# A change to a kernel

A Trainium2 kernel in Tile for eight cores. Each change is traced through the code before it is run; then its result is given, and at the end why.

## The inputs

From the reference program:

~~~python
kernel_name = 'mk_flamingo_gated_d1_seqx_r2_c3399b'
~~~

The reference program's inputs, by name, type and shape, before any split over the cores:

~~~text
x: bfloat16 [4, 1024, 1024]
ctx_2048: bfloat16 [4, 1024, 1024]
g_xattn: bfloat16 [1]
g_ffn: bfloat16 [1]
L0_xattn_Wq: bfloat16 [1024, 1024]
L0_xattn_bq: bfloat16 [1024]
L0_xattn_Wk: bfloat16 [1024, 1024]
L0_xattn_bk: bfloat16 [1024]
L0_xattn_Wv: bfloat16 [1024, 1024]
L0_xattn_bv: bfloat16 [1024]
L0_xattn_Wo: bfloat16 [1024, 1024]
L0_xattn_bo: bfloat16 [1024]
L0_ffn_w_gate: bfloat16 [1024, 64]
L0_ffn_w_shared_up: bfloat16 [1024, 512]
L0_ffn_w_shared_down: bfloat16 [256, 1024]
L0_ffn_w_up: bfloat16 [64, 1024, 256]
L0_ffn_w_down: bfloat16 [64, 128, 1024]
~~~

## The kernel

This version passes the check below. Parts that the changes do not touch are left out, as marked.

~~~python
from contextlib import ExitStack
import numpy as np
import ml_dtypes
import concourse.tile as tile
from concourse import mybir, bass
from concourse.mybir import DependencyInfo, DependencyClass, DependencyReason
from concourse.libnrt import PhysicalAddress, get_dma_mask_from_physical, logical_to_physical_core_id
from concourse.kernels.custom_comms.operand import DstId, remote_transfer
GROUPS = [list(range(8))]
F16 = mybir.dt.float16
BF = mybir.dt.bfloat16
F32 = mybir.dt.float32
I32 = mybir.dt.int32
U32 = mybir.dt.uint32
ACT = mybir.ActivationFunctionType
ALU = mybir.AluOpType
AX = mybir.AxisListType
CAP = 512.0
NX = 2
XL = 4
NA = (1, 1)
def input_shard_spec():
    s = (None, ("core_b", "hbm"), None)
    w = (("core_a", "core_b", "hbm"), None)
    e = (("core_b", "hbm"), None, None)
    return {"x": s, "ctx_2048": s, "L0_xattn_Wq": w, "L0_xattn_Wv": w, "L0_xattn_Wo": w,
            "L0_ffn_w_up": e, "L0_ffn_w_down": e}
def sends(tc, cc, sem, items):
    for arm in tc.SwitchCoreId([mybir.EngineType.Pool], n=128):
        r = arm.logical % 8
        base = arm.logical - r
        ps = arm.pa.phys
        for dst_rank, src, dst, *own in items(r):
            pd = logical_to_physical_core_id(base + dst_rank, arm.node_id_4, trn_type="TRN2")
            pa = PhysicalAddress.from_phys(pd)
            m = get_dma_mask_from_physical(ps, pd)
            cc.remote_dma_fused([remote_transfer(dst_ids=[DstId(rid=pa.rid, pnc=pa.pnc)], dma_engine_mask=m,
                                                 remote_sem=(own[0] if own else sem).sem, src=src, dst=dst)])
def kernel(tc, ins, outs):
# ... lines 40 to 42 left out
    V, S, G, P = nc.vector, nc.scalar, nc.gpsimd, nc.tensor
    out = outs[0]
    pid = nc.partition_id()
    SQ = nc.sync
# ... lines 47 to 78 left out
    vd = nc.dram_tensor("vd", [512, 1024], F16)
    rec = [[nc.dram_tensor(f"rec{h}{q}", [8, 128, 1024], BF) for q in range(2)] for h in range(2)]
    xD = [nc.dram_tensor(f"xD{h}", [1024, 1024], F16) for h in range(2)]
    acc = [[nc.dram_tensor(f"acc{h}{a}", [1024 + 128, 1024], F16) for a in range(NA[h])] for h in range(2)]
    st = ExitStack()
    with st:
        cst = st.enter_context(tc.sbuf_pool(name="cst", bufs=1))
        ps = st.enter_context(tc.psum_pool(name="ps", bufs=1))
        stg = cst.tile([128, 8192], F16, name="stg")
        big = cst.tile([128, 4 * 8192], BF, name="big")
        xn2 = [cst.tile([128, 2, 1024], F16, name=f"xn2{h}") for h in range(2)]
        xB = [cst.tile([128, 8, 256], F16, name=f"xB{h}") for h in range(2)]
        mine = [cst.tile([128, 8, 32], F32, name=f"mine{h}") for h in range(2)]
        RTs = [cst.tile([128, 8, 2, 16], F32, name=f"RTs{h}") for h in range(2)]
        idbf = cst.tile([128, 128], BF, name="idbf")
        SQ.dma_start(out=idbf[:], in_=t_idbf[:])
        last = {}
        k16 = cst.tile([128, 1560], F16, name="k16")
# ... lines 97 to 100 left out
        kf = cst.tile([128, 1], F32, name="kf")
        def mm():
            return ps.tile([128, 512], F32, name="pm", tag="mm", bufs=2)
        ev = [0]
        def evac(o, i):
            ev[0] += 1
            if ev[0] % 2:
                V.tensor_copy(o, i)
            else:
                S.copy(o, i)
        rt = st.enter_context(tc.sbuf_pool(name="rt", bufs=1))
        x2 = [cst.tile([128, 2, 1024], F32, name=f"x2{h}") for h in range(2)]
        xn2T = [cst.tile([128, 8, 256], F16, name=f"xn2T{h}") for h in range(2)]
        st.enter_context(tc.manual_schedule(engines={mybir.EngineType.SP}))
        with tc.collective(replica_groups=GROUPS, shared_outs=[big[:]] + [m[:] for m in mine] + [xB[0][:], xB[1][:], xn2[0][:]] +
# ... lines 116 to 120 left out
            V2 = qkv.tile([128, 64, 128], F16, name="V2")
            Qa = qkv.tile([128, 64, 128], F16, name="Qa")
            Ka = qkv.tile([128, 64, 128], F16, name="Ka")
# ... lines 124 to 130 left out
            xg2 = cst.tile([128, 1024], F16, name="xg2")
# ... lines 132 to 134 left out
            bvo = pj.tile([128, 2, 1024], BF, name="bvo")
            bvb, bob = bvo[:, 0], bvo[:, 1]
            nat = pj.tile([128, 2, 1024], F16, name="nat")
            natn = [0]
            def natb():
                natn[0] += 1
                return nat[:, natn[0] % 2]
# ... lines 142 to 147 left out
            def load_in(t, name, h):
                SQ.dma_start(out=t, in_=ins[name][bass.ds(qn + 2 * h, 1)].rearrange("n (p b) c -> p (n b) c", b=2))
            names = ("L0_xattn_Wk", "L0_xattn_Wv", "L0_xattn_Wq", "L0_xattn_Wo")
            bqk = cst.tile([16, 128], BF, name="bqk")
# ... lines 152 to 164 left out
            def wtr(dst, src, eng=None):
                tt = ps.tile([128, 8, 128], BF, name="tt", tag="tr", bufs=2)
                for c in range(8):
                    P.transpose(tt[:, c], src[:, c * 128:c * 128 + 128], idbf[:])
                (evac if eng is None else V.tensor_copy)(dst, tt[:].rearrange("p c o -> p (c o)"))
            def wshare(i):
                wtr(wown[i], wns[i], V)
                dst = big[:, i * 8192:(i + 1) * 8192].rearrange("p (r f) -> p r f", r=8)
                cc.remote_dma_broadcast_einops(dst, wown[i], remote_sem=sm_w[i], repeat="R p f -> S p R f")
                cc.wait_inc(sm_w[i], 16, acquire=[dst])
            wv = [big[:, i * 8192:(i + 1) * 8192].rearrange("p (o c m) -> p o c m", o=8, c=8) for i in range(4)]
            gtmp = cst.tile([128, 2], BF, name="gtmp")
# ... lines 177 to 181 left out
            tg = cst.tile([128, 2], F32, name="tg")
# ... lines 183 to 188 left out
            bqkf = cst.tile([128, 2, 8], F32, name="bqkf")
            def bias_t():
                bp = ps.tile([128, 16], BF, name="bp", tag="tr", bufs=2)
                P.transpose(bp[:], bqk[:], idbf[0:16, 0:16])
                V.tensor_copy(bqkf[:].rearrange("p a o -> p (a o)"), bp[:])
            def behind(inst, prev):
                i = inst.ins
                p = prev.ins
                tc.add_manual_dep(i, p.name, DependencyInfo(DependencyClass.NoSync, DependencyReason.DATA))
            def layernorm(xin, xout, pool, after=None):
                stt = pool.tile([128, 2, 6], F32, name="stt", tag="stt", bufs=2)
                mv = pool.tile([128, 2], F32, name="mv", tag="mv", bufs=2)
# ... lines 201 to 205 left out
                rs = pool.tile([128, 1], F32, name="rs", tag="rs", bufs=2)
# ... lines 207 to 211 left out
            def prep_c(h):
                for b in range(2):
                    t2 = ps.tile([128, 8, 128], BF, name="t2", tag="tr", bufs=2)
                    for c in range(8):
                        P.transpose(t2[:, c], ct[h][:, b, c * 128:c * 128 + 128], idbf[:])
                    evac(cT[h][:, :, b * 128:b * 128 + 128], t2[:])
            def prep_x(h):
                xT[h] = xB[h]
                for b in range(2):
                    xn = natb()
                    layernorm(xt[h][:, b], xn, pj, last["qk"])
                    yield
                    t1 = ps.tile([128, 8, 128], F16, name="t1", tag="tr", bufs=2)
                    for c in range(8):
                        P.transpose(t1[:, c], xn[:, c * 128:c * 128 + 128], id16)
                    evac(xT[h][:, :, b * 128:b * 128 + 128], t1[:])
                for b in range(2):
                    V.scalar_tensor_tensor(x2[h][:, b], bob, tg[:, 0:1], xt[h][:, b], op0=ALU.mult, op1=ALU.add)
# ... lines 230 to 245 left out
            def proj(h):
                yield from proj_k(h)
                yield from proj_v(h)
                yield from proj_q(h)
            def proj_k(h, pre=None):
                yield from proj_qk(Ka, wv[0], cT[h], 1, h * 256, 256, pre)
# ... lines 252 to 264 left out
            def proj_q(h):
                yield from proj_qk(Qa, wv[2], xT[h][:], 0, h * 256, 256)
            def zero():
                zt = pj.tile([128, 256], F16, name="zt", tag="zt", bufs=1)
                V.tensor_scalar(zt[:], k16[:, 0:256], 1e9, None, op0=ALU.is_gt)
                for h in range(2):
                    for i in range(9):
                        for a in acc[h]:
                            SQ.dma_start(out=a[i * 128:i * 128 + 128, :].rearrange("p (a c) -> p a c", a=4), in_=zt[:].unsqueeze(1).to_broadcast([128, 4, 256]))
                            yield
            aTs = []
            def attn_max(h):
                for b in range(2):
                    g0 = h * 32 + b * 16
                    nmax = pj.tile([128, 16], F32, name="nmax", tag="nmax", bufs=2)
                    for q in range(4):
                        pm = ps.tile([128, 4, 128], F32, name="psc", tag="sc", bufs=2)
                        for j in range(4):
                            g = g0 + q * 4 + j
                            P.matmul(pm[:, j], Qa[0:72, g], Ka[0:72, g], start=True, stop=True)
                        V.tensor_reduce(nmax[:, q * 4:q * 4 + 4], pm[:], axis=AX.X, op=ALU.max, negate=True)
                        yield
                    nm16 = pj.tile([128, 16], F16, name="nm16", tag="nm16", bufs=2)
                    V.tensor_scalar(nm16[:], nmax[:], 1.0 / 64, None, op0=ALU.mult)
                    tm = ps.tile([16, 128], F16, name="tm", tag="tr", bufs=2)
                    P.transpose(tm[:], nm16[:], id16)
                    nmT = pj.tile([16, 128], F16, name="nmT", tag="nmT", bufs=2)
                    V.tensor_copy(nmT[:], tm[:])
                    SQ.dma_start(out=Qa[72:73, g0:g0 + 16, :], in_=nmT[:])
            def attn(h):
                aT = xB[h]
                aTs.append(aT)
                def scores(q):
                    pm = ps.tile([128, 4, 128], F32, name="psc", tag="sc", bufs=2)
                    for j in range(4):
                        g = h * 32 + q * 4 + j
                        P.matmul(pm[:, j], Ka[0:73, g], Qa[0:73, g], start=True, stop=True)
                    pt = pj.tile([128, 4, 128], F16, name="pt", tag="pt", bufs=2)
                    S.activation(pt[:], pm[:], ACT.Exp)
                    return pt
                def values(q, pt):
                    pv = ps.tile([128, 4, 128], F32, name="pv", tag="pv", bufs=2)
                    for j in range(4):
                        g = h * 32 + q * 4 + j
                        P.matmul(pv[:, j], V2[:, g], pt[:, j], start=True, stop=True)
                    rl = pj.tile([64, 512], F32, name="rl", tag="rl", bufs=2)
                    S.activation(rl[:], pv[64:128].rearrange("p j m -> p (j m)"), ACT.Ln)
                    S.activation(rl[:], rl[:], ACT.Exp, scale=-1.0)
                    for od in range(2):
                        a = pv[0:64].rearrange("p j (t h) -> p (j t) h", h=16)[:, :, od::2].rearrange("p n h -> p h n")
                        r_ = rl[:].rearrange("p (n h) -> p n h", h=16)[:, :, od::2].rearrange("p n h -> p h n")
                        V.tensor_tensor(aT[od * 64:od * 64 + 64, :, q * 32:q * 32 + 32], a, r_, op=ALU.mult)
# ... lines 317 to 323 left out
            def wo_ln2(h):
                aT = aTs[h]
                for b in range(2):
# ... lines 327 to 334 left out
                    t1 = ps.tile([128, 8, 128], F16, name="t1", tag="tr", bufs=2)
# ... lines 336 to 339 left out
            def gate(h):
                for b in range(2):
                    pg = ps.tile([128, 64], F32, name="pg", tag="sc", bufs=2)
                    for c in range(8):
                        P.matmul(pg[:], xn2T[h][:, c, b * 128:b * 128 + 128], wg[:, c], start=c == 0, stop=c == 7)
                    s = cst.tile([128, 64], F32, name="s", tag="s", bufs=2)
                    V.tensor_scalar(s[:], pg[:], -80.0, None, op0=ALU.max)
                    S.activation(s[:], s[:], ACT.Exp, scale=-1.0)
                    V.tensor_scalar(s[:], s[:], 1.0, None, op0=ALU.add)
                    V.reciprocal(s[:], s[:])
                    m8 = cst.tile([128, 8], F32, name="m8", tag="m8", bufs=2)
                    V.max(m8[:], s[:])
                    sm = cst.tile([128, 1], F32, name="sm", tag="sm", bufs=2)
                    V.tensor_reduce(sm[:], m8[:, 0:6], axis=AX.X, op=ALU.add)
                    V.reciprocal(sm[:], sm[:])
                    V.memset(m8[:, 6:8], -1.0)
                    rp = cst.tile([128, 64], F32, name="rp", tag="rp", bufs=2)
                    V.match_replace(rp[:], m8[:], s[:], -2.0)
                    V.tensor_scalar(rp[:], rp[:], 0.0, None, op0=ALU.is_lt)
                    V.tensor_scalar(s[:], s[:], sm[:], 1e-30, op0=ALU.mult, op1=ALU.max)
                    for s2 in range(2):
                        V.tensor_tensor(RTs[h][:, s2 * 4:s2 * 4 + 4, b, :], s[:].rearrange("p (q e) -> p q e", q=4),
                                        rp[:].rearrange("p (q e) -> p q e", q=4), op=ALU.mult)
            qr = pid % 4
            base = [cst.tile([128, 16], F32, name=f"base{h}") for h in range(2)]
            def exchange(h):
                exch_w(h)
                exch_x(h)
            def exch_w(h):
                cc.remote_dma_broadcast_einops(mine[h][:], RTs[h][:].rearrange("p s b e -> p s (b e)"), remote_sem=sm_rt[h],
                                               rearrange="R p S f -> S p R f")
                cc.wait_inc(sm_rt[h], 16, acquire=[mine[h][:]])
            def exch_x(h):
                SQ.dma_start(out=xD[h][bass.ds(qr * 256, 256), :].rearrange("(p b) c -> p (b c)", b=2), in_=xn2[h][:].rearrange("p b c -> p (b c)"))
                def items(r):
                    dst = xD[h][(r % 4) * 256:(r % 4) * 256 + 256, :].rearrange("(p b) c -> p (b c)", b=2)
                    return [(r ^ k, xn2[h][:].rearrange("p b c -> p (b c)"), dst) for k in (1, 2, 3)]
                sends(tc, cc, sm_x[h], items)
                cc.wait_inc(sm_x[h], 48, acquire=[xD[h][:]])
            def swiglu(o, g, v, n):
                e1 = rt.tile([128, 256], F32, name="e1", tag="e1", bufs=2)
                e = e1[:, 0:n]
                V.tensor_scalar(e, g, -80.0, None, op0=ALU.max)
                S.activation(e, e, ACT.Exp, scale=-1.0)
                S.activation(e, e, ACT.Ln, bias=1.0)
                S.activation(e, e, ACT.Exp, scale=-1.0)
                V.tensor_tensor(e, e, g, op=ALU.mult)
                V.tensor_tensor(o, e, v, op=ALU.mult)
            def shared(h):
                hT = cst.tile([128, 2, 256], F16, name="hT", tag="hT", bufs=1)
# ... lines 390 to 404 left out
            RR = [None, None]
            wfb = [cst.tile([128, 128], F16, name=f"wfb{h}") for h in range(2)]
            ovf = cst.tile([128, 5], F32, name="ovf")
            ovi = cst.tile([128, 5], I32, name="ovi")
            fo_ = [cst.tile([128, 2, 16], F32, name=f"fo_{h}") for h in range(2)]
            xc = [cst.tile([128, 16], F32, name=f"xc{h}") for h in range(2)]
            def more_tiles(h, n, wu, wd, xa, xT_, ya):
                ct_ = rt.tile([128, 1], F32, name="ct_", tag="ct_", bufs=1)
                V.memset(ct_[:], float(NX))
                with tc.For_i(0, n, 1):
                    V.tensor_scalar(ct_[:], ct_[:], 1.0, None, op0=ALU.add)
                    mx = rt.tile([128, 16], F32, name="mx", tag="mx", bufs=1)
                    V.tensor_scalar(mx[:], xc[h][:], ct_[:], None, op0=ALU.is_equal)
                    t_ = rt.tile([128, 3, 16], F32, name="t_", tag="t_", bufs=1)
                    V.tensor_tensor(t_[:, 0:2], fo_[h][:], mx[:].unsqueeze(1).to_broadcast([128, 2, 16]), op=ALU.mult)
                    V.tensor_tensor(t_[:, 2], mx[:], iota, op=ALU.mult)
                    r3 = rt.tile([128, 3], F32, name="r3x", tag="r3x", bufs=1)
                    V.tensor_reduce(r3[:], t_[:], axis=AX.X, op=ALU.add)
                    ix = rt.tile([128, 3], I32, name="ix", tag="ix", bufs=1)
                    gx = rt.tile([128, 2], U32, name="gx", tag="gx", bufs=1)
                    V.tensor_copy(ix[:, 0:1], r3[:, 2:3])
                    V.tensor_scalar(gx[:, 0:1], r3[:, 0:1], -1.0, 0.0, op0=ALU.add, op1=ALU.max)
                    zz = rt.tile([128, 1], F32, name="zz", tag="zz", bufs=1)
                    V.tensor_scalar(zz[:], r3[:, 0:1], 0.0, kf[:, 0:1], op0=ALU.is_equal, op1=ALU.mult)
# ... lines 429 to 433 left out
                    tp = ps.tile([128, 8, 128], F16, name="tp", tag="tr", bufs=2)
# ... lines 435 to 441 left out
                    hh = rt.tile([128, 128], F16, name="hf", tag="hf", bufs=1)
                    swiglu(hh[:], pu[:, 0:128], pu[:, 128:256], 128)
                    for hf in range(2):
                        pd = ps.tile([128, 512], F32, name="pd", tag="pv", bufs=2)
# ... lines 446 to 463 left out
            def dense_rest(wu, wd, xa, xT_, ya):
                    with tc.For_i(0, 64, 1) as it:
# ... lines 466 to 468 left out
                        for h in range(2):
# ... lines 470 to 472 left out
                            wc = rt.tile([128, 2], F16, name="wc", tag="wc", bufs=1)
                            wcf = rt.tile([128, 2], F32, name="wcf", tag="wcf", bufs=1)
                            SQ.dma_start(out=wc[:], in_=wfb[h][:].rearrange("p (q b e) -> p q b e", b=2, e=16)[:, bass.ds(q, 1), :, bass.ds(e, 1)].rearrange("p q b e -> p (q b e)"))
                            V.tensor_copy(wcf[:], wc[:])
                            for b in range(2):
                                tp = ps.tile([128, 8, 128], F16, name="tp", tag="tr", bufs=2)
# ... lines 479 to 485 left out
                                hh = rt.tile([128, 128], F16, name="hf", tag="hf", bufs=1)
                                swiglu(hh[:], pu[:, 0:128], pu[:, 128:256], 128)
                                for hf in range(2):
                                    pd = ps.tile([128, 512], F32, name="pd", tag="pv", bufs=2)
# ... lines 490 to 493 left out
            def route(h):
                T = {}
                m3 = mine[h][:]
                mq = rt.tile([128, 4, 2, 16], F32, name="mq", tag="mq", bufs=1)
# ... lines 498 to 500 left out
                mk = rt.tile([128, 4, 2, 16], F16, name="mk", tag="mk", bufs=1)
                V.tensor_scalar(mk[:], mq[:], 0.0, None, op0=ALU.is_gt)
                ma = rt.tile([128, 8, 2, 16], F16, name="ma", tag="ma", bufs=1)
                V.tensor_scalar(ma[:].rearrange("p r b e -> p r (b e)"), m3, 0.0, None, op0=ALU.is_gt)
                yield
                pc = ps.tile([128, 16, 16], F32, name="pc", tag="sc", bufs=2)
                P.matmul(pc[:].rearrange("p k e -> p (k e)"), ones, ma[:].rearrange("p r b e -> p (r b e)"), start=True, stop=True)
                cl = rt.tile([128, 2, 16], F32, name="cl", tag="cl", bufs=1)
# ... lines 509 to 512 left out
                bs = rt.tile([128, 16], F32, name="bs", tag="bs", bufs=1)
                V.scalar_tensor_tensor(bs[:], cl[:, 0], flg[:, 0:1], base[h][:], op0=ALU.mult, op1=ALU.add)
                nq = rt.tile([128, 16], F32, name="nq", tag="nq", bufs=1)
                V.tensor_scalar(nq[:], cl[:, 0], flg[:, 1:2], None, op0=ALU.mult)
                V.scalar_tensor_tensor(nq[:], cl[:, 1], flg[:, 0:1], nq[:], op0=ALU.mult, op1=ALU.add)
                ms = rt.tile([128, 4, 16], F16, name="ms", tag="ms", bufs=1)
                V.tensor_tensor(ms[:], mk[:, :, 0], mk[:, :, 1], op=ALU.add)
                pp = ps.tile([128, 4, 16], F32, name="pp", tag="sc", bufs=2)
# ... lines 521 to 523 left out
                pos = rt.tile([128, 4, 2, 16], F32, name="pos", tag="pos", bufs=1)
                V.tensor_copy(pos[:, :, 0], pp[:])
                V.tensor_tensor(pos[:, :, 1], pp[:], mk[:, :, 0], op=ALU.add)
                ok = rt.tile([128, 8, 16], F32, name="ok", tag="ok", bufs=1)
                w16 = rt.tile([128, 8, 16], F16, name="w16", tag="w16", bufs=1)
# ... lines 529 to 535 left out
                pi = rt.tile([128, 128], I32, name="pi", tag="pi", bufs=1)
                V.tensor_scalar(pi[:], p1, -1.0, None, op0=ALU.add)
                ai = rt.tile([128, 128], I32, name="ai", tag="ai", bufs=1)
# ... lines 539 to 541 left out
                af = rt.tile([128, 128], F16, name="af", tag="af", bufs=1)
                bf_ = rt.tile([128, 128], F16, name="bf_", tag="bf_", bufs=1)
# ... lines 544 to 553 left out
                LL = ps.tile([128, 2, 2, 2, 8], F32, name="LL", tag="sc", bufs=2)
                Lms = []
                for eg in range(2):
                    L = ps.tile([128, 2, 16, 8], F32, name="L", tag="pv", bufs=2)
# ... lines 558 to 560 left out
                    Lm = rt.tile([128, 2, 16, 8], F16, name="Lm", tag="Lm", bufs=2)
# ... lines 562 to 569 left out
                NT = 16 + NX
                f = rt.tile([128, 2, NT], F32, name="f", tag="f", bufs=2)
                for eg in range(2):
                    V.tensor_copy(f[:, :, eg * 8:eg * 8 + 8], LL[:, eg, :, 0, :])
                fo = rt.tile([128, 2, 16], F32, name="fo", tag="fo", bufs=1)
                for eg in range(2):
                    V.tensor_copy(fo[:, :, eg * 8:eg * 8 + 8], LL[:, eg, :, 1, :])
                xe = rt.tile([128, 16], F32, name="xe", tag="xe", bufs=1)
                V.tensor_scalar(xe[:], nq[:], 128.0, None, op0=ALU.is_gt)
                cs = rt.tile([128, 2, 16], F32, name="cs", tag="cs", bufs=1)
# ... lines 580 to 585 left out
                exn = rt.tile([128, NX], F32, name="exn", tag="exn", bufs=1)
                for xi in range(NX):
                    mx = rt.tile([128, 16], F32, name="mx", tag="mx", bufs=1)
                    V.scalar_tensor_tensor(mx[:], cs[:, cur], float(xi + 1), xe[:], op0=ALU.is_equal, op1=ALU.mult)
                    t_ = rt.tile([128, 3, 16], F32, name="t_", tag="t_", bufs=1)
                    V.tensor_tensor(t_[:, 0:2], fo[:], mx[:].unsqueeze(1).to_broadcast([128, 2, 16]), op=ALU.mult)
                    V.tensor_tensor(t_[:, 2], mx[:], iota, op=ALU.mult)
                    r3 = rt.tile([128, 3], F32, name="r3", tag="r3", bufs=2)
# ... lines 594 to 599 left out
                V.tensor_tensor(xc[h][:], cs[:, cur], xe[:], op=ALU.mult)
                V.tensor_scalar(ovf[:, h:h + 1], cs[:, cur, 15:16], float(-NX), 0.0, op0=ALU.add, op1=ALU.max)
                V.tensor_scalar(xe[:], nq[:], 256.0, None, op0=ALU.is_gt)
                V.tensor_reduce(ovf[:, 2 + h:3 + h], xe[:], axis=AX.X, op=ALU.add)
                exi = rt.tile([128, NX], I32, name="exi", tag="exi", bufs=2)
                V.tensor_copy(exi[:], exn[:])
                gi = rt.tile([128, NT], U32, name="gi", tag="gi", bufs=2)
                V.tensor_scalar(gi[:], f[:, 0], -1.0, 0.0, op0=ALU.add, op1=ALU.max)
                si = rt.tile([128, NT], U32, name="si", tag="si", bufs=2)
                z_ = rt.tile([128, NT], F32, name="z_", tag="z_", bufs=1)
# ... lines 610 to 612 left out
            def moe(seq):
                N = len(seq)
                D = 3
                def gather(i):
                    h, t = seq[i]
                    G.indirect_dma_start(out=xgb[i % D], out_offset=None, in_=xD[h][:], in_offset=bass.IndirectOffsetOnAxis(ap=RR[h][0][:, t:t + 1], axis=0))
                def extra(h, xi):
                    ev_ = SQ.value_load(RR[h][3][0:1, xi:xi + 1], min_val=0, max_val=15)
                    SQ.dma_start(out=wx[xi][0].rearrange("p (c m) -> p c m", c=8), in_=ins["L0_ffn_w_up"][bass.ds(ev_, 1)].rearrange("n (c p) m -> p (n c) m", p=128))
                    SQ.dma_start(out=wx[xi][1], in_=ins["L0_ffn_w_down"][bass.ds(ev_, 1)].rearrange("n p m -> p (n m)"))
                def W(t):
                    if t < 16:
                        return WU[t], WD[t]
                    return wx[t - 16][0].rearrange("p (c m) -> p c m", c=8), wx[t - 16][1]
                def turn(i):
                    tp = ps.tile([128, 8, 128], F16, name="tp", tag="tr", bufs=2)
                    for c in range(8):
                        P.transpose(tp[:, c], xgb[i % D][:, c * 128:c * 128 + 128], id16)
                    V.tensor_copy(xgTb[i % 2], tp[:])
                def up(i):
                    wu = W(seq[i][1])[0]
                    pu = mm()
                    for y in range(2):
                        for c in range(8):
                            P.matmul(pu[:, y * 128:y * 128 + 128], wu[:, c, y * 128:y * 128 + 128], xgTb[i % 2][:, c], start=c == 0, stop=c == 7)
                    hh = rt.tile([128, 128], F16, name="hh", tag="hh", bufs=2)
                    swiglu(hh[:], pu[:, 0:128], pu[:, 128:256], 128)
                    return hh
                def down(i, hh):
                    h, t = seq[i]
                    wd = W(t)[1]
                    gi, si, f, exi = RR[h]
                    y = yb[i % 2]
                    for hf in range(2):
                        pd = ps.tile([128, 512], F32, name="pd", tag="pv", bufs=2)
                        P.matmul(pd[:], hh[:], wd[:, hf * 512:hf * 512 + 512], start=True, stop=True)
                        S.activation(y[:, hf * 512:hf * 512 + 512], pd[:], ACT.Copy, scale=f[:, 1, t:t + 1])
                    G.indirect_dma_start(out=acc[h][0][:], out_offset=bass.IndirectOffsetOnAxis(ap=si[:, t:t + 1], axis=0),
                                         in_=y, in_offset=None, compute_op=ALU.add)
                xload = {0: False, 1: False}
                for i in range(D):
                    gather(i)
                turn(0)
                prev = None
                for i in range(N):
                    if i + 1 < N:
                        turn(i + 1)
                    if i + D < N:
                        gather(i + D)
                    hh = up(i)
                    if prev is not None:
                        down(i - 1, prev)
                    prev = hh
                    if i in (11, 13):
                        extra(0, (i - 11) // 2)
                    if i in (18, 20):
                        extra(1, (i - 18) // 2)
                    yield i
                down(N - 1, prev)
                yield N
            fl = lambda t: t.rearrange("p c t -> p (c t)")
            def pdst(h, k):
                return fl((xB[0], xB[1], xn2[0])[k][:]) if h == 0 else big[:, k * 2048:k * 2048 + 2048].bitcast(F16)
            def ret_send(h):
                rows = lambda lo: acc[h][0][lo, :].rearrange("(p b) c -> p (b c)", b=2)
                def items(r):
                    return [(r ^ k, rows(slice((r ^ k) % 4 * 256, (r ^ k) % 4 * 256 + 256)), pdst(h, k - 1), sm_p[k if h else 0]) for k in (1, 2, 3)]
                sends(tc, cc, None, items)
            def ret_add(h):
                own = fl((xn2[1], xB[0])[h][:])
                SQ.dma_start(out=own, in_=acc[h][0][bass.ds(qr * 256, 256), :].rearrange("(p b) c -> p (b c)", b=2))
                yield
                ob = fl(xn2[1][:]).bitcast(BF)
                x2f = x2[h][:].rearrange("p b c -> p (b c)")
                if h == 0:
                    cc.wait_inc(sm_p[0], 16 * 3, acquire=[pdst(0, i) for i in range(3)])
                    for i in range(3):
                        V.tensor_tensor(own, own, pdst(0, i), op=ALU.add)
                        yield
                    V.scalar_tensor_tensor(ob, own, tg[:, 1:2], x2f, op0=ALU.mult, op1=ALU.add)
                    yield
                else:
                    for i in range(3):
                        cc.wait_inc(sm_p[1 + i], 16, acquire=[pdst(1, i)])
                        if i < 2:
                            V.tensor_tensor(own, own, pdst(1, i), op=ALU.add)
                    for q in range(2):
                        c = slice(q * 1024, q * 1024 + 1024)
                        V.tensor_tensor(own[:, c], own[:, c], pdst(1, 2)[:, c], op=ALU.add)
                        V.scalar_tensor_tensor(ob[:, c], own[:, c], tg[:, 1:2], x2f[:, c], op0=ALU.mult, op1=ALU.add)
                        ret_out(1, q)
                    yield
            def ret_out(h, q=0):
                ob = fl(xn2[1][:]).bitcast(BF)
                sends(tc, cc, sm_o[h][q], lambda r: [(0, ob[:, q * 1024:q * 1024 + 1024], rec[h][q][r])])
            def final(h, q, lo, hi):
                with tc.If(pid == 0):
                    of = out[:].rearrange("n t c -> (n t) c")[h * 2048:h * 2048 + 2048]
                    if lo == 0:
                        cc.wait_inc(sm_o[h][q], 16 * 4 + 8 * 4, acquire=[rec[h][q][:]])
                    for r in range(2 * lo, 2 * hi, 2):
                        SQ.dma_start(out=of[r * 256:r * 256 + 512].rearrange("(x b) c -> x b c", b=2)[:, q], in_=rec[h][q][r:r + 2].rearrange("r p c -> (r p) c"))
            SQ.dma_start(out=kf[:], in_=t_cf[:])
            flg = cst.tile([128, 2], F32, name="flg")
            wg = cst.tile([128, 8, 64], BF, name="wg")
            V.memset(base[0][:], 0.0)
            scrA = big[:, 0:8192].bitcast(F16)
            AV = scrA[:, 0:4096].rearrange("p (v a m) -> p v a m", v=2, a=16)
            Bh = scrA[:, 4096:6144]
            Bw = Bh.rearrange("p (m b e) -> p b m e", b=16, e=8)
            iorep = scrA[:, 6144:8192].rearrange("p (a m) -> p a m", a=16)
            def run(*gs):
                for g in gs:
                    for _ in g:
                        pass
            def take(g, n):
                for _ in range(n):
                    next(g, None)
            WU, WD = [None] * 16, [None] * 16
            for k in range(2):
                for i in range(4):
                    e, o = i + 9 * k, k * 4096
                    WU[e] = (V2f if i < 2 else Qaf)[:, o + (i % 2) * 2048:o + (i % 2) * 2048 + 2048]
                    WD[e] = Kaf[:, o + i * 1024:o + i * 1024 + 1024]
            for i in range(5):
                WU[4 + i] = big[:, 8192 + i * 3072:8192 + i * 3072 + 2048]
                WD[4 + i] = big[:, 8192 + i * 3072 + 2048:8192 + i * 3072 + 3072]
            for i in range(3):
                WU[13 + i] = big[:, 24576 + i * 3072:24576 + i * 3072 + 2048]
                WD[13 + i] = big[:, 24576 + i * 3072 + 2048:24576 + i * 3072 + 3072] if i < 2 else big[:, 23552:24576]
            WU = [w.rearrange("p (c m) -> p c m", c=8) for w in WU]
            def loadw(lo, hi):
                for e in range(lo, hi):
                    SQ.dma_start(out=WU[e], in_=ins["L0_ffn_w_up"][e].rearrange("(c p) m -> p c m", p=128))
                    SQ.dma_start(out=WD[e], in_=ins["L0_ffn_w_down"][e])
            def run(*gs):
                for g in gs:
                    for _ in g:
                        pass
            def take(g, n):
                for _ in range(n):
                    next(g, None)
            gd = cst.tile([1, 2], F32, name="gd")
            def guard(h):
                SQ.dma_start(out=gd[:, 0:1], in_=mine[h][0:1, 0, 0:1])
            def pace(i):
                SQ.dma_start(out=gd[:, 1:2], in_=yb[i % 2][0:1, 0:2].bitcast(F32))
            prep_c(0)
            wtr(big[:, 0:1024], wkn[0])
            wshare(1)
            bias_t()
            wsh = {2: 2, 4: 3}
            def pre(oc):
                if oc:
                    wtr(big[:, oc * 1024:oc * 1024 + 1024], wkn[oc])
                if oc in wsh:
                    wshare(wsh[oc])
            run(proj_k(0, pre))
            for i in range(2):
                SQ.dma_start(out=Qa[64:72, i * 32:i * 32 + 32], in_=t_qm[:, i * 32:i * 32 + 32])
            load_in(xt[1], "x", 1)
            SQ.dma_start(out=flg[:], in_=t_fl[bass.ds(pid, 1), :].to_broadcast([128, 2]))
            SQ.dma_start(out=wg[:], in_=ins["L0_ffn_w_gate"][:].rearrange("(c p) e -> p c e", p=128))
            for i in range(4):
                G.memset(V2[:, i * 16:i * 16 + 16, 64:128], 1.0)
            prep_c(1)
            run(prep_x(0))
            for i, _ in enumerate(proj_k(1)):
                pass
            SQ.dma_start(out=scrA[:, 6144:8192], in_=t_io[:])
            run(proj_v(0))
            z = zero()
            for _ in proj_q(0):
                take(z, 1)
            v1, q1, px = proj_v(1), proj_q(1), prep_x(1)
            for i, _ in enumerate(attn_max(0)):
                if i % 2:
                    take(v1, 1)
                take(z, 1)
            run(v1)
            run(px)
            take(q1, 2)
            for i, _ in enumerate(attn(0)):
                if i % 2:
                    take(q1, 1)
            run(z)
            run(q1)
            loadw(4, 9)
            loadw(0, 4)
            am = attn_max(1)
            for _ in wo_ln2(0):
                take(am, 1)
            run(am)
            for c in range(2):
                SQ.dma_start(out=wsu[c], in_=ins["L0_ffn_w_shared_up"][c * 512:c * 512 + 512].rearrange("(c p) e -> p c e", p=128))
            SQ.dma_start(out=wsd, in_=ins["L0_ffn_w_shared_down"][:].rearrange("(c p) e -> p c e", p=128))
            gate(0)
            exchange(0)
            guard(0)
            a1 = attn(1)
            s0 = shared(0)
            take(a1, 4)
            take(s0, 1)
            take(a1, 4)
            r0 = route(0)
            take(r0, 1)
            take(s0, 1)
            take(a1, 2)
            take(r0, 1)
            take(s0, 2)
            take(a1, 3)
            take(s0, 2)
            run(a1)
            run(s0)
            loadw(9, 13)
            wo1 = wo_ln2(1)
            take(wo1, 2)
            take(r0, 2)
            run(r0)
            run(wo1)
            exch_x(1)
            gate(1)
            exch_w(1)
            guard(1)
            LEAD = 14
            tA = list(range(14)) + [16, 17, 14, 15]
            tB = list(range(12)) + [16, 17] + list(range(12, 16))
            seq = [(0, t) for t in tA[:LEAD]]
            for k in range(len(tA)):
                seq.append((1, tB[k]))
                if LEAD + k < len(tA):
                    seq.append((0, tA[LEAD + k]))
            lastA = max(i for i, x in enumerate(seq) if x[0] == 0)
            m = moe(seq)
            s1, r1 = shared(1), route(1)
            for i in range(LEAD - 4):
                take(m, 1)
                if i in (4, 6, 8):
                    pace(i % 2)
                    loadw(11 + i // 2, 12 + i // 2)
                if i >= 1:
                    take(s1, 1)
            run(s1, r1)
            a0 = None
            for i in m:
                k = i - lastA
                if k == 1:
                    overflow()
                if k == 2:
                    a0 = ret_add(0)
                    take(a0, 1)
                    ret_send(0)
                if k >= 3 and i < len(seq) - 1:
                    pace(i - 1)
                    if k < 5:
                        take(a0, 2)
                    if k == 5:
                        ret_out(0, 0)
                        ret_out(0, 1)
                    if 6 <= k <= 13:
                        final(0, (k - 6) // 4, (k - 6) % 4, (k - 6) % 4 + 1)
            a1 = ret_add(1)
            take(a1, 1)
            ret_send(1)
            run(a1)
            for q in range(2):
                final(1, q, 0, 4)
            pa.close()
~~~

## The check

Each version is built for the chip and then run in the instruction-level simulator with its race detector on. The run must end, and the outputs must be finite and agree with the reference within bounds. A version can fail by a data race, a semaphore race, a deadlock, NaN or inf, wrong values, a read of memory that it has not written, or a refusal by the build. The simulator fills memory that was never written with NaN and refuses most reads of bytes that still belong to an earlier tile. Tile gives a tile its slot at its first write; tiles of one tag take their slots in the order in which the code first writes them, while other ready work may be reordered; a deadlock over slots is found when the kernel is built.

## Change 1, to the kernel above

~~~diff
--- before.py
+++ after.py
@@ -835,6 +835,9 @@
             exch_w(1)
             guard(1)
             LEAD = 14
+            KA = 6
+            KO = (8, 8)
+            KF = lambda k: max(0, min(8, 2 * (k - 9)))
             tA = list(range(14)) + [16, 17, 14, 15]
             tB = list(range(12)) + [16, 17] + list(range(12, 16))
             seq = [(0, t) for t in tA[:LEAD]]
@@ -864,13 +867,14 @@
                     ret_send(0)
                 if k >= 3 and i < len(seq) - 1:
                     pace(i - 1)
-                    if k < 5:
+                    if KA <= k < KA + 2:
                         take(a0, 2)
-                    if k == 5:
-                        ret_out(0, 0)
-                        ret_out(0, 1)
-                    if 6 <= k <= 13:
-                        final(0, (k - 6) // 4, (k - 6) % 4, (k - 6) % 4 + 1)
+                    if k in KO:
+                        ret_out(0, KO.index(k))
+                    for q in range(KF(k), KF(k + 1)):
+                        final(0, q // 4, q % 4, q % 4 + 1)
+            for q in range(KF(len(seq) - lastA - 1), 8):
+                final(0, q // 4, q % 4, q % 4 + 1)
             a1 = ret_add(1)
             take(a1, 1)
             ret_send(1)
~~~

### Trace

1. The diff, hunk by hunk.
   - Hunk 1 adds the Python constants `KA = 6`, `KO = (8, 8)` and `KF = lambda k: max(0, min(8, 2 * (k - 9)))`. No tile, tag, bank or semaphore is new.
   - Hunk 2a moves the `take(a0, 2)` steps from k = 3, 4 to `KA <= k < KA + 2`. It touches `own` = `xn2[1]`, `pdst(0, 0..2)` = `xB[0]`, `xB[1]`, `xn2[0]`, and `sm_p[0]`.
   - Hunk 2b replaces the two calls at k == 5, `ret_out(0, 0)` and `ret_out(0, 1)`, by `if k in KO: ret_out(0, KO.index(k))`. It touches `rec[0][q]` and `sm_o[0][q]`.
   - Hunk 2c replaces the eight calls of `final` at k = 6..13 by ranges of `KF`, and adds a loop after `m` for any remainder. It touches `sm_o[0][q]`, `rec[0][q]` and `out`.

2. The loop indices first. `seq` starts with 14 pairs of h = 0. For k = 0..3 the builder loop adds one h = 1 pair and one h = 0 pair each, giving indices 14 to 21, and then 14 more h = 1 pairs. So N = 36 and `lastA` = 21. `moe` yields 0..35 and then 36. Ten values are consumed before `for i in m`, so i runs 10..36 and k runs -11..15. The guard `k >= 3 and i < len(seq) - 1` means i < 35, so the guarded block runs for k = 3..13.

3. Hunk 2a: does `a0` still get all its steps? `ret_add(0)` yields once after the DMA into `own`, once after each of the three adds, and once after the `scalar_tensor_tensor` that writes `ob`: five yields. `take(a0, 1)` at k = 2 gives the first. At k = 6, `take(a0, 2)` runs `cc.wait_inc(sm_p[0], 16 * 3, ...)`, add 0 and add 1. At k = 7 it runs add 2 and the write of `ob`. That makes 1 + 2 + 2 = 5, so `ob` is fully written in program order before k = 8.

4. Do the buffers of step 3 survive the longer delay? `own` and `ob` are both `xn2[1]`. Of the printed lines, the next user after `a0` is `ret_add(1)`, whose `ob` is the same tile and which is created after the loop. Its `own` is `xB[0]`, which is `pdst(0, 0)`, and that is last read by add 0 at k = 6, also before. The h = 1 receive areas are `big[:, k * 2048:...]`, disjoint from these tiles. The delay leaves the order of these accesses intact, and Tile tracks the local dependencies. The 48 for `sm_p[0]` comes from three sends issued by `ret_send(0)` at k = 2, which is still emitted once on every core.

5. Hunk 2b: the trips of the `ret_out` condition. `k in KO` asks for k == 8.
   - k = 3..7: false, nothing.
   - k = 8 (i = 29): true. `KO.index(8)` returns the first position of 8, which is 0, so `ret_out(0, 0)` is emitted.
   - k = 9..13: false, nothing.

   Is there any second call at k = 8? The statement is an `if`, not a loop over `KO`, so there is one call per trip and k takes the value 8 once. The second entry of the tuple is never reached.

6. Is `ret_out(0, 1)` emitted anywhere else? The calls of `ret_out` in the printed program are this one and `ret_out(1, q)` inside `ret_add(1)`, which uses h = 1. The partly omitted functions precede the return phase or concern the expert loop, except `overflow`, called at k == 1. At that point `a0` has not been created and `ob` is not yet the result, so the printed code gives no other sender of `rec[0][1]`. The half `ob[:, 1024:2048]` for h = 0 is sent by no core.

7. Hunk 2c: who consumes that half? `KF(9)` = 0, `KF(10)` = 2, `KF(11)` = 4, `KF(12)` = 6, `KF(13)` = 8, and `KF(14)` = 8 by the clamp.
   - k = 3..8: `KF(k)` and `KF(k + 1)` are both 0, so the range is empty.
   - k = 9: q = 0, 1, giving `final(0, 0, 0, 1)` and `final(0, 0, 1, 2)`.
   - k = 10: q = 2, 3, giving `final(0, 0, 2, 3)` and `final(0, 0, 3, 4)`.
   - k = 11: q = 4, 5, giving `final(0, 1, 0, 1)` and `final(0, 1, 1, 2)`.
   - k = 12: q = 6, 7.
   - k = 13: empty. The trailing loop starts at `KF(36 - 21 - 1)` = `KF(14)` = 8, so it is empty too.

   All eight output blocks are covered once each, so the schedule of `final` by itself is complete.

8. The waits against the increments. In `final`, `lo == 0` gives `cc.wait_inc(sm_o[h][q], 16 * 4 + 8 * 4, acquire=[rec[h][q][:]])`. For (0, 0) the wait is emitted at k = 9, after the sends at k = 8. All eight cores run `ret_out(0, 0)`, and the constant 96 is the one that served the passing code with that same call, so this wait is met. For (0, 1) the wait is emitted at k = 11 inside `tc.If(pid == 0)`. The sends that name `sm_o[0][1]` through `sends(tc, cc, sm_o[h][q], ...)` were the removed `ret_out(0, 1)` calls, and no replacement exists. The wait asks for 96 with no increment coming.

9. Could another send satisfy it? The line that creates `sm_o` is left out. If its entries are distinct, (0, 1) receives zero. If two entries shared one semaphore, the sends would still number one set fewer than the waits, so a wait would be left short of its increments. Core 0 would stop in either arrangement.

10. Could the failure show first as a read of unwritten `rec[0][1]`? The DMA from `rec[h][q][r:r + 2]` into `out` is behind the wait that acquires `rec[0][1]`, so those reads do not start. Wrong or NaN output would need the run to end, which that wait prevents. The debugging page of the Trainium skill lists an unsatisfiable semaphore wait among the usual causes of a kernel-level hang.

11. The remaining places. `pace(i - 1)` is unchanged, the expert pipeline and its pool tags are untouched, and no operand shape or dtype changed. The h = 1 return path still sends both halves and waits for both.

12. Weighing. Moving the adds, and the ranges of `KF`, close cleanly. `KO.index(k)` on a tuple with equal entries drops the second half's send on every core, and core 0's wait for it at k = 11 cannot be met on any schedule. The forecast is a hang on core 0 at `final(0, 1, 0, 1)`, or the same unmet wait reported at build.

Verdict before the run: it deadlocks (chance of passing: 2 in 100).

### Result

The version deadlocked.

~~~text
concourse.bass_interp.DeadlockException: Deadlock detected!
 Core 2 deadlocked waiting for Sem97 (barrier_Pool_Activation_PE_DVE_SP_release), sem=0 is_ge 1 in instruction I-10572
 Core 2 deadlocked waiting for Sem97 (barrier_Pool_Activation_PE_DVE_SP_release), sem=0 is_ge 1 in instruction I-10570
~~~

## Trying a fix

Steps 5, 6 and 8 found the fault: `KO.index(8)` never yields 1, so `sm_o[0][1]` misses its 96 on core 0. The message names only core 2, held at Sem97, 0 against 1 (I-10572, I-10570), likely a consequence. Both entries of `KO` must be tested.

~~~diff
--- before.py
+++ after.py
@@ -870,6 +870,7 @@
                     if KA <= k < KA + 2:
                         take(a0, 2)
-                    if k in KO:
-                        ret_out(0, KO.index(k))
+                    for q in range(2):
+                        if k == KO[q]:
+                            ret_out(0, q)
                     for q in range(KF(k), KF(k + 1)):
                         final(0, q // 4, q % 4, q % 4 + 1)
~~~

At k = 8 the loop emits `ret_out(0, 0)` and `ret_out(0, 1)`, after `ob` is written at k = 7 and before `final` first waits at k = 9 and k = 11. Each semaphore gets the same sends as in the passing kernel. No tile or count is new. The remaining risk is the later return itself: a remote write whose order rested on the earlier adds, which the deadlock may have hidden. The adds still precede `ret_send(1)`, so a pass is likely. Chance of passing: 88 in 100.

The patched version passed the check.

The run confirms that sending both halves at k = 8 cures the fault: with the adds at k = 6 and 7 and the `KF` ranges kept, no deadlock or race is left in the simulator. The patched version was not run on a chip. The patch adds no order and gives up no part of the change. It does not show how core 0's missing count left core 2 at its barrier. The printed code shows no second place to mend.

## Why change 1 failed

The rule is that of `cc.wait_inc` as this kernel calls it: the announcement holds no engine, but core 0's DMA from `rec[0][1]` needs the announced count, and every count announced here is also waited for at the kernel's end. Before the change, `ret_out(0, 0)` and `ret_out(0, 1)` stood as two explicit calls, so no lookup could drop one.

A chip would likely hang too (not run): the Trainium skill's page on debugging hangs lists an unsatisfiable semaphore wait as a usual cause.

The trace in hindsight. The forecast was right, by the right cause. Step 5 decided it, with steps 6 and 8. Step 4 is false in one point: the next printed user of `xn2[1]` after the steps of `a0` is `ret_out(0, 0)` at k = 8, which reads `ob`, not `ret_add(1)`; the forecast does not turn on it.

Step 12's place, "a hang on core 0 at `final(0, 1, 0, 1)`", is inferred: the message prints core 2 at a barrier. Its alternative at build did not occur. Step 9 rested on the unprinted creation of `sm_o`, and covered both cases. The trace named no second fault, and the patched version showed none. It kept the moved adds and the ranges of `KF`, so its pass bears out in the simulator what steps 3, 4 and 7 concluded of them.

To carry over. When a schedule of sends is rewritten as a table looked up by `index` under an `if`, run it with the table's actual values, repeated entries included, and count the sends against every wait that stays.
